# Aggregate phase: per-tile slot counts, a sort network for non-power-of-two slot counts, and the condition that selects the slots program

A Trainium2 kernel in raw Bass, reviewed for correctness before it was run.

## The reference

~~~python
import numpy as np
import jax
import jax.numpy as jnp
def _softmax(x, axis=-1):
    return jax.nn.softmax(x, axis=axis)
def _gelu(x):
    return jax.nn.gelu(x, approximate=True)
def _silu(x):
    return jax.nn.silu(x)
def _sigmoid(x):
    return jax.nn.sigmoid(x)
def _layernorm(x, axis=-1, eps=1e-05):
    m = jnp.mean(x, axis=axis, keepdims=True)
    v = jnp.var(x, axis=axis, keepdims=True)
    return (x - m) / jnp.sqrt(v + eps)
def _scatter_add(tgt, idx, src, axis=0):
    return tgt.at[idx].add(src)
def _segment_sum(src, seg, n):
    return jax.ops.segment_sum(src, seg, n)
kernel_name = 'mk_adj_preln_d2_adj_r2_d778f5'
def setup_inputs(seed: int=0):
    np.random.seed(seed)
    _w = jnp.asarray
    def _rec_inputs():
        import jax
        import jax.numpy as jnp
        _gk = jax.random.key(seed)
        x = -9.806e-05 + 1 * jax.random.normal(jax.random.fold_in(_gk, 1), (8, 1024, 64), jnp.float32)
        _w = (1.0 + jnp.arange(1024, dtype=jnp.float32)) ** (-0.5)
        _w = _w / _w.mean()
        _pij = jnp.clip(0.015625 * _w[:, None] * _w[None, :], 0.0, 1.0)
        _a = jax.random.uniform(jax.random.fold_in(_gk, 2), (8, 1024, 1024)) < _pij
        _af = _a.astype(jnp.float32)
        adj = _af
        _nm = jnp.ones((8, 1024), dtype=bool)
        nodemask = _nm
        return (x, adj, nodemask)
    x, adj, nodemask = _rec_inputs()
    def _L0_gnn_setup():
        import jax, jax.numpy as jnp
        import numpy as np
        B, N, DIM, H = (8, 512, 64, 8)
        SCALE = DIM ** (-0.5)
        key = jax.random.key(seed)
        ks = jax.random.split(key, 6)
        x = jax.random.normal(ks[0], (B, N, DIM), dtype=jnp.float32)
        adj = (jax.random.uniform(ks[1], (B, N, N)) < 0.05).astype(jnp.float32)
        W_qkv = jax.random.normal(ks[2], (3 * H * DIM, DIM), dtype=jnp.float32) * DIM ** (-0.5)
        W_proj = jax.random.normal(ks[3], (DIM, H * DIM), dtype=jnp.float32) * (H * DIM) ** (-0.5)
        b_proj = jnp.zeros((DIM,), dtype=jnp.float32)
        W_gamma = jax.random.uniform(ks[4], (2, DIM), dtype=jnp.float32) * 0.01
        b_gamma = jnp.zeros((2,), dtype=jnp.float32)
        return {'x': x, 'adj': adj, 'W_qkv': W_qkv, 'W_proj': W_proj, 'b_proj': b_proj, 'W_gamma': W_gamma, 'b_gamma': b_gamma}
    _L0_gnn_all = _L0_gnn_setup()
    _L0_gnn_in = {k: v for k, v in _L0_gnn_all.items() if k in ('W_qkv', 'W_proj', 'b_proj', 'W_gamma', 'b_gamma')}
    del _L0_gnn_all
    def _L1_gnn_setup():
        import jax, jax.numpy as jnp
        import numpy as np
        B, N, C, H = (8, 256, 64, 128)
        T, K = (10, 2)
        TAUS = (0.25, 0.5, 0.75)
        WTS = (0.25, 0.5, 0.25)
        EPS_GIN = 0.0
        AVG_DEG = 32.0
        key = jax.random.key(seed)
        ks = jax.random.split(key, 6)
        x = jax.random.normal(ks[0], (B, N, C), jnp.float32)
        u = jax.random.uniform(ks[1], (B, N, N))
        a = u < AVG_DEG / N
        adj = jnp.maximum(a, jnp.swapaxes(a, 1, 2)).astype(jnp.float32)
        mask = jax.random.bernoulli(ks[2], 0.9, (B, N))
        W1 = jax.random.normal(ks[3], (C, H), jnp.float32) / np.float32(np.sqrt(C))
        b1 = jnp.zeros((H,), jnp.float32)
        W2 = jax.random.normal(ks[4], (H, C), jnp.float32) / np.float32(np.sqrt(H))
        b2 = jnp.zeros((C,), jnp.float32)
        return {'x': x, 'adj': adj, 'mask': mask, 'W1': W1, 'b1': b1, 'W2': W2, 'b2': b2}
    _L1_gnn_all = _L1_gnn_setup()
    _L1_gnn_in = {k: v for k, v in _L1_gnn_all.items() if k in ('W1', 'b1', 'W2', 'b2')}
    del _L1_gnn_all
    return {'x': x, 'adj': adj, 'nodemask': nodemask, 'L0_gnn_W_qkv': _L0_gnn_in['W_qkv'], 'L0_gnn_W_proj': _L0_gnn_in['W_proj'], 'L0_gnn_b_proj': _L0_gnn_in['b_proj'], 'L0_gnn_W_gamma': _L0_gnn_in['W_gamma'], 'L0_gnn_b_gamma': _L0_gnn_in['b_gamma'], 'L1_gnn_W1': _L1_gnn_in['W1'], 'L1_gnn_b1': _L1_gnn_in['b1'], 'L1_gnn_W2': _L1_gnn_in['W2'], 'L1_gnn_b2': _L1_gnn_in['b2']}
def reference(x, adj, nodemask, L0_gnn_W_qkv, L0_gnn_W_proj, L0_gnn_b_proj, L0_gnn_W_gamma, L0_gnn_b_gamma, L1_gnn_W1, L1_gnn_b1, L1_gnn_W2, L1_gnn_b2):
    import jax
    import jax.numpy as jnp
    def _L0_gnn_ref(x, adj, W_qkv, W_proj, b_proj, W_gamma, b_gamma):
        import jax, jax.numpy as jnp
        import numpy as np
        B, N, DIM, H = (8, 512, 64, 8)
        SCALE = DIM ** (-0.5)
        b, n, c = x.shape
        qkv = jnp.einsum('bnc,kc->bnk', x, W_qkv)
        qkv = qkv.reshape(b, n, 3, H, DIM).transpose(0, 3, 1, 2, 4)
        q, k, v = (qkv[..., 0, :], qkv[..., 1, :], qkv[..., 2, :])
        attn = jnp.einsum('bhnd,bhmd->bhnm', q, k) * SCALE
        gamma = jnp.exp(x @ W_gamma.T + b_gamma)
        g0 = gamma[:, None, :, 0:1]
        g1 = gamma[:, None, :, 1:2]
        attn = g0 * attn + g1 * adj[:, None]
        attn = jax.nn.softmax(attn, axis=-1)
        out = jnp.einsum('bhnm,bhmd->bnhd', attn, v).reshape(b, n, H * DIM)
        return out @ W_proj.T + b_proj
    def _L1_gnn_ref(x, adj, mask, W1, b1, W2, b2):
        import jax, jax.numpy as jnp
        import numpy as np
        B, N, C, H = (8, 256, 64, 128)
        T, K = (10, 2)
        TAUS = (0.25, 0.5, 0.75)
        WTS = (0.25, 0.5, 0.25)
        EPS_GIN = 0.0
        AVG_DEG = 32.0
        Bc, Nc, Cc = x.shape
        eye = jnp.eye(Nc, dtype=bool)
        adj_ = jnp.where(eye, 1.0, adj)
        neigh = (adj_ > 0) & ~eye
        ni = neigh.astype(jnp.int32)
        rank = jnp.cumsum(ni, axis=-1) - ni
        nb = ni.sum(-1)
        skip = jnp.where(nb > T, (nb + K - 1) // K, 1)
        skip = jnp.maximum(skip, 1)
        sk = skip[:, :, None]
        rem = neigh & (sk > 1) & (rank % sk == sk - 1) & mask[:, :, None]
        rem = rem | jnp.swapaxes(rem, 1, 2)
        adj_d = jnp.where(rem, 0.0, adj_)
        nd = adj_d > 0
        vals = jnp.where(nd[..., None], x[:, None, :, :], jnp.inf)
        s = jnp.sort(vals, axis=2)
        nv = nd.sum(2)
        agg = jnp.zeros_like(x)
        for tau, w in zip(TAUS, WTS):
            pos = jnp.asarray(tau, x.dtype) * jnp.maximum(nv - 1, 0).astype(x.dtype)
            lo = jnp.floor(pos).astype(jnp.int32)
            hi = jnp.ceil(pos).astype(jnp.int32)
            frac = (pos - lo.astype(x.dtype))[..., None]
            idx_lo = jnp.broadcast_to(lo[:, :, None, None], (Bc, Nc, 1, Cc))
            idx_hi = jnp.broadcast_to(hi[:, :, None, None], (Bc, Nc, 1, Cc))
            v_lo = jnp.take_along_axis(s, idx_lo, axis=2)[:, :, 0, :]
            v_hi = jnp.take_along_axis(s, idx_hi, axis=2)[:, :, 0, :]
            agg = agg + jnp.asarray(w, x.dtype) * (v_lo + frac * (v_hi - v_lo))
        agg = jnp.where(nv[..., None] > 0, agg, 0.0)
        out = (1.0 + EPS_GIN) * x + agg
        h = jax.nn.relu(out @ W1 + b1)
        y = h @ W2 + b2
        return y * mask[..., None].astype(y.dtype)
    h = jnp.maximum(_layernorm(x, axis=-1), 0.0)
    x = x + _L0_gnn_ref(h, adj, L0_gnn_W_qkv, L0_gnn_W_proj, L0_gnn_b_proj, L0_gnn_W_gamma, L0_gnn_b_gamma)
    h = jnp.maximum(_layernorm(x, axis=-1), 0.0)
    x = x + _L1_gnn_ref(h, adj, nodemask, L1_gnn_W1, L1_gnn_b1, L1_gnn_W2, L1_gnn_b2)
    return x
_drawn_inputs = setup_inputs
def setup_inputs(seed=0):
    import zlib
    import numpy as np
    out = dict(_drawn_inputs(seed))
    spreads = {'L0_gnn_b_proj': (0.0, 0.1),
     'L0_gnn_b_gamma': (0.0, 0.8),
     'L1_gnn_b1': (0.0, 0.1),
     'L1_gnn_b2': (0.0, 0.1)}
    factors = {'L0_gnn_W_gamma': 8.0}
    for name, (base, spread) in spreads.items():
        noise = np.random.default_rng([zlib.crc32(name.encode()), seed]).standard_normal(out[name].shape)
        drawn = base * np.exp(spread * noise) if base else spread * noise
        out[name] = jnp.asarray(drawn.astype(out[name].dtype))
    for name, factor in factors.items():
        out[name] = (out[name] * factor).astype(out[name].dtype)
    return out
~~~

## The kernel before

This version passed the check below.

Parts that the change does not touch are left out, as marked.

~~~python
import concourse.bass as bass
from concourse import mybir
from contextlib import ExitStack
FP32 = mybir.dt.float32
BF16 = mybir.dt.bfloat16
FP16 = mybir.dt.float16
INT32 = mybir.dt.int32
UINT8 = mybir.dt.uint8
ALU = mybir.AluOpType
ACT = mybir.ActivationFunctionType
AX = mybir.AxisListType
P = 128
BANK = 512
class Shapes:
    def __init__(self, x, w_qkv, w1):
        self.B, self.N, self.C = x.shape
        self.T = self.N // P
        self.F = w_qkv.shape[0] // 3
        self.D = self.C
        self.H = self.F // self.D
        self.HP = self.H // 2
        self.HID = w1.shape[1]
TAUS = (0.25, 0.5, 0.75)
WTS = (0.25, 0.5, 0.25)
DEG_T = 10.0
EPS = 1e-5
# ... lines 27 to 29 left out
def layer_norm_relu(nc, x, h, tmp, mean, var, y, t):
    v = nc.vector
    G, C = x.shape[1], x.shape[2]
# ... lines 33 to 60 left out
def setup_phase(nc, S, d, sb):
    with ExitStack() as ctx:
        buf = lambda n, s, dt=FP32: ctx.enter_context(nc.sbuf_tensor(n, s, dt))
        sem = lambda n: ctx.enter_context(nc.semaphore(n))
        KT = 3 * S.F // P
# ... lines 66 to 74 left out
        ps = ctx.enter_context(nc.psum_tensor("ps_setup", [P, 8 * BANK], FP32))
# ... lines 76 to 83 left out
        def _(act):
# ... lines 85 to 95 left out
            ):
                act.dma_start(dst, src).then_inc(loaded_w, 16)
        @block.gpsimd
        def _(pool):
# ... lines 100 to 142 left out
def attention_phase(nc, S, d, sb):
    with ExitStack() as ctx:
        buf = lambda n, s, dt=FP32: ctx.enter_context(nc.sbuf_tensor(n, s, dt))
        sem = lambda n: ctx.enter_context(nc.semaphore(n))
# ... lines 147 to 165 left out
        ps = ctx.enter_context(nc.psum_tensor("ps_att", [P, 8 * BANK], FP32))
# ... lines 167 to 179 left out
        HALVES = S.N // BANK
# ... lines 181 to 183 left out
        JOBS = Q0 + S.HP * HALVES
# ... lines 185 to 187 left out
        JA, JV = n_act(JOBS - 1), n_vec(JOBS - 1)
# ... lines 189 to 208 left out
        def _(pe):
            with pe.Fori(0, S.B) as b:
                wait_alone(pe, h_ready, b + 1, passed)
                for j in range(JOBS):
# ... lines 213 to 224 left out
                    elif j < 4:
                        nc.tensor.matmul(bank(j), sb["wgam0"][:], hT[:, (j - 2) * BANK:(j - 1) * BANK],
                                         start=True, stop=True).then_inc(job_done, 1)
                    elif j == 4:
                        for k in range(S.T):
# ... lines 230 to 232 left out
                    elif j < V0 or j >= Q0:
                        pair, half = divmod(j - (K0 if j < V0 else Q0), HALVES)
                        first = S.F if j < V0 else 0
                        nc.tensor.matmul(bank(j % 8), sb["wqkvT"][:, first + pair * P:first + (pair + 1) * P],
                                         hT[:, half * BANK:(half + 1) * BANK],
                                         start=True, stop=True).then_inc(job_done, 1)
                    else:
                        k = j - V0
                        nc.tensor.matmul(bank(j % 8), hT[:, k * P:(k + 1) * P], sb["wqkvT"][:, 2 * S.F:3 * S.F],
                                         start=True, stop=True).then_inc(job_done, 1)
                def scores(n, u, h):
                    pe.wait_ge(s_read, n * S.H + h + 1)
# ... lines 245 to 251 left out
                def turn(n, h):
                    g = n * S.H + h
                    pe.wait_ge(p_done, g + 3)
                    for half in range(HALVES):
                        pe.wait_ge(t_read_a if half else t_read_v, g + 1)
                        for k in range(BANK // P):
                            c = half * BANK + k * P
# ... lines 259 to 277 left out
                def project(n):
# ... lines 279 to 282 left out
                    last.then_inc(y_done, 1)
                def tile(n, u, first=False):
                    pe.wait_ge(q_ready, n + 1)
                    scores(n, u, 0)
# ... lines 287 to 350 left out
        def _(v):
# ... lines 352 to 357 left out
            with v.Fori(0, S.B) as b:
# ... lines 359 to 399 left out
                def finish(n, i):
# ... lines 401 to 404 left out
                    nc.vector.tensor_tensor(x1, x1, y_sb[:], ALU.add).then_inc(tile_done, 1)
                def tile(i2, u, first=False):
                    i = i2 * 2 + u
                    n = b * S.T + i
                    v.wait_ge(adj_ready[u], (b * (S.T // 2) + i2) * 16 + 16)
                    nc.vector.tensor_scalar(bias_t[u][:], adj_t[u][:], g1[:, i:i + 1] if isinstance(i, int)
                                            else g1[:, bass.ds(i, 1)], None, ALU.mult).then_inc(adj_free, 1)
                    v.drain()
                    take_max(n, u, 0)
                    for h in range(S.H):
# ... lines 415 to 421 left out
                        if h == 2 and not first:
                            finish(n - 1, i - 1)
                tile(0, 0, first=True)
                tile(0, 1)
                with v.Fori(1, S.T // 2) as i2:
# ... lines 427 to 431 left out
def sort_phase(nc, S, d, sb):
    with ExitStack() as ctx:
        buf = lambda n, s, dt=FP32: ctx.enter_context(nc.sbuf_tensor(n, s, dt))
        sem = lambda n: ctx.enter_context(nc.semaphore(n))
        BP = S.B // 2
        tmp = buf("ln_tmp1", [P, S.T * S.B, S.C])
        mean, var, y, t = (buf(f"ln1_{n}", [P, S.T * S.B]) for n in ("mean", "var", "y", "t"))
        keys = [buf(f"keys{i}", [P, BP * S.N]) for i in range(2)]
        ps = ctx.enter_context(nc.psum_tensor("ps_sort", [P, 8 * BANK], FP32))
# ... lines 441 to 444 left out
        STEPS = levels * (levels + 1) // 2
        JOBS = BP * S.N // BANK
        PER = BANK // P
        @block.tensor
        def _(pe):
            pe.wait_ge(normed, 1)
            for j in range(JOBS):
                pair, first = divmod(j * PER, S.T)
                for k in range(PER):
                    last = nc.tensor.transpose(ps[:, j * BANK + k * P:j * BANK + (k + 1) * P],
                                               sb["h"][:, first + k, 2 * pair:2 * pair + 2, :]
                                               .rearrange("p b c -> p (b c)"), sb["ident"][:])
                last.then_inc(turned, 1)
# ... lines 458 to 463 left out
        def _(v):
            layer_norm_relu(nc, sb["x1"][:].rearrange("p t b c -> p (t b) c"), sb["h"][:].rearrange("p t b c -> p (t b) c"),
                            tmp[:], mean[:], var[:], y[:], t[:]).then_inc(normed, 1)
            for j in range(0, JOBS, 2):
                v.wait_ge(turned, j + 1)
                nc.vector.tensor_copy(keys[0][:, j * BANK:(j + 1) * BANK], ps[:, j * BANK:(j + 1) * BANK])
            v.wait_ge(copied_a, JOBS // 2)
            v.drain()
            src, dst = keys
            size = 2
            while size <= S.N:
                a, o = (x[:].rearrange("p (n k) -> p n k", k=size) for x in (src, dst))
                half = size // 2
                lo, hi = a[:, :, 0:half], a[:, :, size - 1:half - 1:-1]
                nc.vector.tensor_tensor(o[:, :, 0:half], lo, hi, ALU.min)
                nc.vector.tensor_tensor(o[:, :, size - 1:half - 1:-1], lo, hi, ALU.max)
                v.drain()
                src, dst = dst, src
                step = size // 4
                while step:
                    a, o = (x[:].rearrange("p (n two k) -> p n two k", two=2, k=step) for x in (src, dst))
                    nc.vector.tensor_tensor(o[:, :, 0, :], a[:, :, 0, :], a[:, :, 1, :], ALU.min)
                    nc.vector.tensor_tensor(o[:, :, 1, :], a[:, :, 0, :], a[:, :, 1, :], ALU.max)
                    v.drain()
                    src, dst = dst, src
                    step //= 2
                size *= 2
            nc.vector.tensor_copy(dst[:], src[:]).then_inc(is_sorted, 1)
        @block.sync
        def _(sp):
            sp.wait_ge(is_sorted, 1)
            for pair in range(BP):
                sp.dma_start(d["sorted"][2 * pair:2 * pair + 2].rearrange("b c n -> (b c) n"),
                             keys[(STEPS + 1) % 2][:, pair * S.N:(pair + 1) * S.N]).then_inc(stored, 16)
            sp.wait_ge(stored, 16 * BP)
SLOTS = (0, 64, 32, 32, 32, 32, 32, 32)
def thin_phase(nc, S, d, sb):
    with ExitStack() as ctx:
        buf = lambda n, s, dt=FP32: ctx.enter_context(nc.sbuf_tensor(n, s, dt))
        sem = lambda n: ctx.enter_context(nc.semaphore(n))
        Q = len(TAUS)
        adj_t = [buf(f"cadj{u}", [P, S.N]) for u in range(2)]
        keep = buf("keep", [P, S.T, S.N], BF16)
        rem = buf("rem", [P, S.T, S.N], BF16)
        rank = buf("rank", [P, S.T, S.N], FP16)
        nearT = buf("tnearT", [P, S.T, S.N], BF16)
        deg, odd, skip, first, second = (buf(n, [P, S.T]) for n in ("deg", "odd", "skip", "first", "second"))
        deg_i = buf("deg_i", [P, S.T], INT32)
        load = buf("load", [P, S.B, S.T])
        top = buf("top", [P, 1])
        top1 = buf("top1", [1, 1])
        ps = ctx.enter_context(nc.psum_tensor("ps_thin", [P, 8 * BANK], FP32))
        bank = lambda k, n=1: ps[:, k * BANK:(k + n) * BANK]
        adj_ready = [sem(f"cadj_ready{u}") for u in range(2)]
        adj_read, near_made, turned, turn_read, near_done, deg_done, deg_read, near_stored, top_done, top_turned, passed = (
# ... lines 519 to 553 left out
        def _(v):
# ... lines 555 to 557 left out
            with v.Fori(0, S.B) as b:
                for k in range(S.T):
# ... lines 560 to 564 left out
                    v.drain()
                    nc.vector.tensor_tensor_scan(rank[:, k, :], keep[:, k, :], keep[:, k, :], 0.0, ALU.add, ALU.max)
                v.drain()
                nc.vector.tensor_copy(deg[:], rank[:, :, S.N - 1])
# ... lines 569 to 582 left out
                v.drain()
                nc.vector.tensor_scalar(first[:], second[:], 0.5, None, ALU.mult)
                v.drain()
                for k in range(S.T):
                    nc.vector.tensor_scalar(rem[:, k, :], rank[:, k, :], first[:, k:k + 1], None, ALU.is_equal)
                v.drain()
                for k in range(S.T):
# ... lines 590 to 593 left out
                v.drain()
                nc.vector.tensor_tensor(keep[:], keep[:], rem[:], ALU.subtract).then_inc(near_made, 1)
                for k in range(S.T):
                    v.wait_ge(turned, b * S.T + k + 1)
# ... lines 598 to 601 left out
                    own_block = nearT[:, k, k * P:(k + 1) * P]
                    last = nc.vector.tensor_tensor(own_block, own_block, sb["ident_b"][:], ALU.max)
                last.then_inc(near_done, 1)
                v.wait_ge(deg_done, b + 1)
# ... lines 606 to 608 left out
            for k in range(S.T):
                nc.vector.tensor_scalar(load[:, :, k], degs[:, :, k], 1.0 / SLOTS[k] if SLOTS[k] else 0.0, None, ALU.mult)
            v.drain()
            nc.vector.reduce_max(top[:], load[:].rearrange("p b t -> p (b t)"), axis=AX.X).then_inc(top_done, 1)
            for q in range(Q):
                nc.vector.tensor_scalar(sb["bias"][:, :, q], sb["deg"][:], WTS[q] * TAUS[q],
                                        WTS[q] * (1.0 - TAUS[q]), ALU.mult, ALU.add)
            v.wait_ge(top_turned, 1)
            nc.vector.reduce_max(top1[:], bank(3)[0:1, 0:P], axis=AX.X)
            v.drain()
            nc.vector.tensor_scalar(sb["fits"][:], top1[:], -1.0, None, ALU.is_le)
def mlp_phase(nc, S, d, sb):
    with ExitStack() as ctx:
        buf = lambda n, s, dt=FP32: ctx.enter_context(nc.sbuf_tensor(n, s, dt))
        sem = lambda n: ctx.enter_context(nc.semaphore(n))
        mix = [buf(f"mix{w}", [P, S.T, S.C]) for w in range(2)]
        res = [buf(f"res{w}", [P, S.T, S.C]) for w in range(2)]
        mixT, hidT = buf("mixT", [S.C, S.N]), buf("hidT", [S.HID, S.N])
        ps = ctx.enter_context(nc.psum_tensor("ps_mlp", [P, 8 * BANK], FP32))
        bank = lambda k, n=1: ps[:, k * BANK:(k + n) * BANK]
        names = ("mix_ready", "mixT_done", "mixT_read", "hid_done", "hid_read", "y_done", "res_done", "mlp_passed")
        mix_ready, mixT_done, mixT_read, hid_done, hid_read, y_done, res_done, passed = (sem(n) for n in names)
# ... lines 631 to 645 left out
        def _(pe):
            with pe.Fori(0, B2) as b2:
                for w in range(2):
# ... lines 649 to 654 left out
                    for half in range(HALVES):
                        last = nc.tensor.matmul(bank(2 + half)[0:S.HID, :], sb["w1"][:],
                                                mixT[:, half * BANK:(half + 1) * BANK], start=True, stop=True)
                    last.then_inc(hid_done, 1)
                    pe.wait_ge(hid_read, b + 1)
                    for k in range(S.T):
                        last = nc.tensor.matmul(bank(4 + w)[:, k * S.C:(k + 1) * S.C], hidT[:, k * P:(k + 1) * P],
                                                sb["w2"][:], start=True, stop=True)
                    last.then_inc(y_done, 1)
        @block.scalar
# ... lines 665 to 675 left out
        def _(v):
            with v.Fori(0, B2) as b2:
                for w in range(2):
# ... lines 679 to 683 left out
                    nc.vector.tensor_tensor(res[w][:], bank(4 + w)[:, 0:S.T * S.C].rearrange("p (t c) -> p t c", c=S.C),
                                            sb["b2"][:][:, None, :].to_broadcast([P, S.T, S.C]), ALU.add)
                    v.drain()
                    nc.vector.tensor_tensor(res[w][:], res[w][:], sb["mask"][:, bass.ds(b * S.T, S.T)][:, :, None]
                                            .to_broadcast([P, S.T, S.C]), ALU.mult)
                    v.drain()
                    nc.vector.tensor_tensor(res[w][:], res[w][:], sb["x1"][:, :, bass.ds(b, 1), :]
                                            .rearrange("p t o c -> p (t o) c"), ALU.add).then_inc(res_done, 1)
def counting_program(nc, S, d, sb, B, X):
    Q, CB, HALVES = len(TAUS), 4, S.N // BANK
# ... lines 694 to 697 left out
    def sync(sp):
        with sp.Fori(0, S.B) as b:
# ... lines 700 to 702 left out
            with sp.Fori(0, S.C // 2) as c2:
                for w in range(2):
                    sp.wait_ge(X["below_done"], b * S.C + c2 * 2 + w + 1)
                    sp.dma_start(level[w][:], d["sorted"][bass.ds(b, 1), bass.ds(c2 * 2 + w, 1), :]
                                 .rearrange("o c n -> (o c) n").to_broadcast([P, S.N])).then_inc(X["level_ready"][w], 16)
    def gpsimd(pool):
        pool.sem_inc(X["below_done"], 2)
        with pool.Fori(0, S.B) as b:
            with pool.Fori(0, S.C // 2) as c2:
                for w in range(2):
# ... lines 713 to 719 left out
                    for k in range(S.T):
                        nc.gpsimd.tensor_scalar(below[w][:, k, :], level[w][:], own[w][:, k:k + 1], None, ALU.is_gt)
                    nc.gpsimd.tensor_tensor(gap[w][:, 1:], level[w][:, 1:], level[w][:, :-1], ALU.subtract)
                    nc.gpsimd.tensor_copy(gap[w][:, 0:1], level[w][:, 0:1])
                    pool.drain().then_inc(X["below_done"], 1)
# ... lines 725 to 756 left out
    def vector(v):
        v.sem_inc(X["summed"], 2 * S.T)
        v.sem_inc(X["near_free"], 1)
        with v.Fori(0, S.B) as b:
            with v.Fori(0, S.C // 2) as c2:
                for w in range(2):
                    for i in range(S.T):
                        g = (b * S.C + c2 * 2 + w) * S.T + i
                        v.wait_ge(X["ramped"], g + 1 + CB)
                        for q in range(Q):
                            last = nc.vector.scalar_tensor_tensor(
                                ramp[i % 2][:, q, :], ramp[i % 2][:, q, :], WTS[q], gap[w][:], ALU.min, ALU.mult,
                                accum_out=agg[:, i, q, bass.ds(c2 * 2 + w, 1)])
                        last.then_inc(X["summed"], 1)
# ... lines 771 to 776 left out
BIG = 2.0 ** 100
LOG = {2 ** k: k for k in range(11)}
def slots_program(nc, S, d, sb, B, X):
    Q, CB, HALVES = len(TAUS), 4, S.N // BANK
    ps = B["ps"]
    bank = lambda k, n=1: ps[:, k * BANK:(k + n) * BANK]
    level, gap, below, own, ramp, nearT = (B[n] for n in ("level", "gap", "below", "own", "ramp", "nearT"))
    order, near0, vals, tmp, hot, parts, agg0, aggs, own_bias, wts, fit = (
        B[n] for n in ("order", "near0", "vals", "tmp", "hot", "parts", "agg0", "aggs", "own_bias", "wts", "fit"))
    rest = B["rest"]
    BY_VECTOR, BY_SCALAR, BY_POOL = range(0, 1), range(1, 6), range(6, 8)
    LV = len(level)
    C4 = S.C // LV
    G = 2
    SB = BANK // S.C
    GROUPS = sum(SLOTS) // G
    BANKS = sum(SLOTS) // SB
    TILES = S.T - 1
    D1, D2 = SLOTS[1], SLOTS[2]
    CH = S.C // S.T
    GB = 4
    slots0 = lambda t, unit: 0 if isinstance(t, int) and t == 1 else D1 // unit + (t - 2) * (D2 // unit)
    group0 = lambda b, t: b * GROUPS + slots0(t, G)
    bank0 = lambda b, t: b * BANKS + slots0(t, SB)
    def sync(sp):
        with sp.Fori(0, S.B) as b:
            wait_alone(sp, X["order_read"], b * S.T + 2, X["passed"])
            wait_alone(sp, X["near0_copied"], b + 1, X["passed"])
            sp.dma_start(nearT[:].rearrange("p t n -> p (t n)"), d["near"][bass.ds(b, 1)]
                         .rearrange("o p n -> (o p) n")).then_inc(X["near_ready"], 16)
            with sp.Fori(0, C4) as c4:
                for w in range(LV):
# ... lines 809 to 813 left out
                    sp.dma_start(level[w][:, 1:], d["sorted"][bass.ds(b, 1), bass.ds(c4 * LV + w, 1), :]
                                 .rearrange("o c n -> (o c) n").to_broadcast([P, S.N])).then_inc(X["level_ready"][w], 16)
    def gpsimd(pool):
        pool.sem_inc(X["below_p"], LV)
# ... lines 818 to 820 left out
        with pool.Fori(0, S.B) as b:
            with pool.Fori(0, C4) as c4:
                for w in range(LV):
                    c = b * S.C + c4 * LV + w
                    K = BY_POOL[0]
# ... lines 826 to 834 left out
                    pool.wait_ge(X["summed"], c + 1)
                    nc.gpsimd.tensor_tensor(gap[w % 2][:], level[w][:, 1:], level[w][:, :-1], ALU.subtract)\
                        .then_inc(X["gap_made"], 1)
    def tensor(pe):
# ... lines 839 to 845 left out
                for k in range(S.T):
                    last = nc.tensor.matmul(bank(2 * w + half), near0[:, k, :],
                                            below[w][:, k, half * BANK:(half + 1) * BANK],
                                            start=(k == 0), stop=(k == S.T - 1))
            last.then_inc(X["counted"], 1)
        def gather(g0, v0, g):
            s = g * G
            pe.wait_ge(X["hot_done"], g0 + g + 1)
            if s % SB == 0:
                pe.wait_ge(X["vals_read"], v0 + s // SB + 1)
            for u in range(G):
                o = bank(GB + s // SB % 4)[:, (s % SB + u) * S.C:(s % SB + u + 1) * S.C]
                for k in range(S.T):
                    for part in range(3):
                        last = nc.tensor.matmul(o, hot[g % 2][:, u, k, :], parts[:, k, part, :],
                                                start=(k == 0 and part == 0), stop=(k == S.T - 1 and part == 2))
            last.then_inc(X["hot_used"], 1)
        def stage(b, t, groups, g0=0, v0=0):
            for j in range(CH):
                count(b * S.C + t * CH + j, j % 2)
                for g in range(groups * j // CH, groups * (j + 1) // CH):
                    gather(g0, v0, g)
        with pe.Fori(0, S.B) as b:
            pe.wait_ge(X["ramped"], b * S.C + 2)
            for k in range(S.T):
                pe.wait_ge(X["order_read"], b * S.T + k + 1)
                pe.wait_ge(X["near_ready"], b * 16 + 16)
                for half in range(HALVES):
                    for j in range(k + 1):
                        last = nc.tensor.matmul(bank(2 * (k % 2) + half), (sb["ones_b"] if j < k else sb["upto_b"])[:],
                                                nearT[:, j, half * BANK:(half + 1) * BANK],
                                                start=(j == 0), stop=(j == k))
                last.then_inc(X["order_done"], 1)
            pe.wait_ge(X["order_read"], b * S.T + S.T + 2)
            pe.wait_ge(X["near0_copied"], b + 2)
            stage(b, 0, D1 // G, group0(b, 1), bank0(b, 1))
            stage(b, 1, D2 // G, group0(b, 2), bank0(b, 2))
            with pe.Fori(2, S.T - 1) as t:
                stage(b, t, D2 // G, group0(b, t + 1), bank0(b, t + 1))
            stage(b, S.T - 1, 0)
    def scalar(act):
        act.sem_inc(X["below_a"], LV)
        act.sem_inc(X["ramped"], 2)
        act.sem_inc(X["near0_copied"], 1)
        act.sem_inc(X["vals_read"], 4)
        def compare(b, c4, w):
            c = b * S.C + c4 * LV + w
            act.wait_ge(X["counted"], c + 1)
# ... lines 894 to 898 left out
        def ramps(b, c4, w):
            c = b * S.C + c4 * LV + w
            act.wait_ge(X["counted"], c + 3)
            act.wait_ge(X["summed"], c + 1)
            for q in range(Q):
                last = nc.scalar.activation(ramp[w % 2][:, q, :], bank(2 * (w % 2), 2), ACT.Relu,
                                            bias=B["bias_b"][:, 0, q:q + 1], scale=-WTS[q])
            last.then_inc(X["ramped"], 1)
        def take(g0, v_free, k):
            act.wait_ge(X["hot_used"], g0 + (k + 1) * (SB // G) + 2)
            act.wait_ge(X["vals_free"], v_free)
            nc.scalar.copy(vals[:, k * SB * S.C:(k + 1) * SB * S.C], bank(GB + k % 4)).then_inc(X["vals_read"], 1)
        def stage(b, t, first=False, last=False):
            for j in range(CH):
                if not (last and j == CH - 1):
                    compare(b, t * (CH // LV) + (j + 1) // LV, (j + 1) % LV)
                ramps(b, t * (CH // LV) + j // LV, j % LV)
                if first:
                    take(group0(b, 1), b * TILES + 1, j)
            if not first and not last:
                for k in range(D2 // SB):
                    take(group0(b, t + 1), b * TILES + t + 1, k)
        with act.Fori(0, S.B) as b:
            act.wait_ge(X["near_ready"], b * 16 + 16)
            act.wait_ge(X["near_free"], b + 1)
            nc.scalar.copy(B["bias_b"][:], sb["bias"][:, bass.ds(b * S.T, S.T), :])
            nc.scalar.copy(near0[:], nearT[:, :, 0:P]).then_inc(X["near0_copied"], 1)
            act.wait_ge(X["bias_made"], b + 1)
            compare(b, 0, 0)
            stage(b, 0, first=True)
            stage(b, 1)
            with act.Fori(2, S.T - 1) as t:
                stage(b, t)
            stage(b, S.T - 1, last=True)
    def vector(v):
        v.sem_inc(X["below_v"], LV)
        v.sem_inc(X["summed"], 2)
        v.sem_inc(X["near_free"], 1)
        v.sem_inc(X["order_read"], 2)
        v.sem_inc(X["vals_free"], 1)
        def compare(b, c4, w):
            c = b * S.C + c4 * LV + w
            v.wait_ge(X["counted"], c + 1)
# ... lines 942 to 947 left out
        def sums(b, c4, w):
# ... lines 949 to 951 left out
            for q in range(Q):
                last = nc.vector.scalar_tensor_tensor(
                    ramp[w % 2][:, q, :], ramp[w % 2][:, q, :], WTS[q], gap[w % 2][:], ALU.min, ALU.mult,
                    accum_out=agg0[:, q, bass.ds(c4 * LV + w, 1)])
            last.then_inc(X["summed"], 1)
        def one_hot(base, t, g):
            v.wait_ge(X["hot_used"], base + g + 1)
            for u in range(G):
                last = nc.vector.tensor_scalar(hot[g % 2][:, u, :, :], order[:, :, bass.ds(t * P, P)],
                                               float(g * G + u + 1), None, ALU.is_equal)
            last.then_inc(X["hot_done"], 1)
        def between(b, t, i, n, groups, g0=0, first=False, last=False):
            for j in range(CH * i // n, CH * (i + 1) // n):
                for g in range(groups * j // CH, groups * (j + 1) // CH):
                    one_hot(g0, t + 1, g)
                if not (last and j == CH - 1):
                    compare(b, t * (CH // LV) + (j + 1) // LV, (j + 1) % LV)
                sums(b, t * (CH // LV) + j // LV, j % LV)
        def sort_stage(b, t, slots, groups=0, g0=0, last=False):
            v.wait_ge(X["vals_read"], bank0(b, t) + slots // SB + 4)
            C, E = S.C, slots * S.C
            src, dst = vals[:, 0:E], tmp[:, 0:E]
            steps, i, size = LOG[slots] * (LOG[slots] + 1) // 2, 0, 2
            while size <= slots:
                half, step = size // 2, size // 2
                while step:
                    if step == half:
                        a, o = (x.rearrange("p (n k c) -> p n k c", k=size, c=C) for x in (src, dst))
                        lo, hi = a[:, :, 0:half, :], a[:, :, size - 1:half - 1:-1, :]
                        o_lo, o_hi = o[:, :, 0:half, :], o[:, :, size - 1:half - 1:-1, :]
                    else:
                        a, o = (x.rearrange("p (n two k) -> p n two k", two=2, k=step * C) for x in (src, dst))
                        lo, hi, o_lo, o_hi = a[:, :, 0, :], a[:, :, 1, :], o[:, :, 0, :], o[:, :, 1, :]
                    nc.vector.tensor_tensor(o_lo, lo, hi, ALU.min)
                    nc.vector.tensor_tensor(o_hi, lo, hi, ALU.max)
                    between(b, t, i, steps, groups, g0, last=last)
                    v.drain()
                    src, dst = dst, src
                    step, i = step // 2, i + 1
                size *= 2
            w = wts[:, bass.ds(t, 1), 0:slots].rearrange("p o s -> p (o s)")
            nc.vector.tensor_tensor(dst.rearrange("p (s c) -> p s c", c=C), src.rearrange("p (s c) -> p s c", c=C),
                                    w[:, :, None].to_broadcast([P, slots, C]), ALU.mult)
            v.drain()
            nc.vector.reduce_sum(aggs[:, bass.ds(t, 1), :].rearrange("p o c -> p (o c)"),
                                 dst.rearrange("p (s c) -> p c s", c=C), axis=AX.X).then_inc(X["vals_free"], 1)
        for k in range(1, S.T):
            nc.vector.memset(fit[:, k:k + 1], float(SLOTS[k]))
        nc.vector.memset(fit[:, 0:1], float(D2))
        with v.Fori(0, S.B) as b:
            hb = sb["h"][:, :, bass.ds(b, 1), :].rearrange("p t o c -> p (t o) c")
            nc.vector.tensor_copy(parts[:, :, 0, :], hb)
            v.drain()
            nc.vector.tensor_tensor(rest[:], hb, parts[:, :, 0, :], ALU.subtract)
            v.drain()
            nc.vector.tensor_copy(parts[:, :, 1, :], rest[:])
            v.drain()
            nc.vector.tensor_tensor(rest[:], rest[:], parts[:, :, 1, :], ALU.subtract)
            v.drain()
            nc.vector.tensor_copy(parts[:, :, 2, :], rest[:])
            nc.vector.tensor_scalar(own_bias[:], hb, 1.0 + 2.0 ** -23, 1.0 / BIG, ALU.mult, ALU.max)
            v.drain()
            nc.vector.tensor_scalar(own_bias[:], own_bias[:], -BIG, None, ALU.mult).then_inc(X["bias_made"], 1)
            n = sb["deg"][:, bass.ds(b * S.T, S.T)]
            at, off, off2 = B["at"], B["off"], B["off2"]
            for q in range(Q):
                v.drain()
                nc.vector.tensor_scalar(at[:], n, TAUS[q] - 1.0, -TAUS[q], ALU.mult, ALU.add)
                v.drain()
                nc.vector.tensor_tensor(at[:], at[:], fit[:], ALU.add)
                v.drain()
                nc.vector.tensor_tensor(off[:], sb["slot"][:][:, None, :].to_broadcast([P, S.T, D1]),
                                        at[:][:, :, None].to_broadcast([P, S.T, D1]), ALU.subtract)
                v.drain()
                nc.vector.tensor_scalar(off2[:], off[:], -1.0, None, ALU.mult)
                v.drain()
                nc.vector.tensor_tensor(off[:], off[:], off2[:], ALU.min)
                v.drain()
                nc.vector.tensor_scalar(off[:], off[:], 1.0, 0.0, ALU.add, ALU.max)
                v.drain()
                if q == 0:
                    nc.vector.tensor_scalar(wts[:], off[:], WTS[q], None, ALU.mult)
                else:
                    nc.vector.scalar_tensor_tensor(wts[:], off[:], WTS[q], wts[:], ALU.mult, ALU.add)
            for k in range(S.T):
                v.wait_ge(X["order_done"], b * S.T + k + 1)
                nc.vector.tensor_tensor(order[:, k, :], bank(2 * (k % 2), 2), nearT[:, k, :], ALU.mult)\
                    .then_inc(X["order_read"], 1)
            v.drain()
            compare(b, 0, 0)
            between(b, 0, 0, 1, D1 // G, group0(b, 1))
            sort_stage(b, 1, D1, D2 // G, group0(b, 2))
            with v.Fori(2, S.T - 1) as t:
                sort_stage(b, t, D2, D2 // G, group0(b, t + 1))
            sort_stage(b, S.T - 1, D2, last=True)
            v.drain().then_inc(X["near_free"], 1)
            nc.vector.tensor_tensor(aggs[:, 0, :], agg0[:, 0, :], agg0[:, 1, :], ALU.add)
            v.drain()
            nc.vector.tensor_tensor(aggs[:, 0, :], aggs[:, 0, :], agg0[:, 2, :], ALU.add)
            v.drain()
            nc.vector.tensor_tensor(hb, hb, aggs[:], ALU.add)
    return dict(sync=sync, gpsimd=gpsimd, tensor=tensor, scalar=scalar, vector=vector)
def aggregate_phase(nc, S, d, sb):
    with ExitStack() as ctx:
        buf = lambda n, s, dt=FP32: ctx.enter_context(nc.sbuf_tensor(n, s, dt))
        sem = lambda n: ctx.enter_context(nc.semaphore(n))
        Q, D1 = len(TAUS), max(SLOTS)
        B = dict(
            nearT=buf("nearT", [P, S.T, S.N], BF16),
# ... lines 1061 to 1065 left out
            ps=ctx.enter_context(nc.psum_tensor("ps_agg", [P, 8 * BANK], FP32)),
        )
        counting, slots = dict(B), dict(B)
        with ExitStack() as other:
            counting["level"] = [other.enter_context(nc.sbuf_tensor(f"level{w}", [P, S.N], FP32)) for w in range(2)]
            counting["agg"] = other.enter_context(nc.sbuf_tensor("agg", [P, S.T, Q, S.C], FP32))
        slots.update(
            level=[buf(f"slevel{w}", [P, S.N + 1]) for w in range(4)],
            order=buf("order", [P, S.T, S.N], FP16),
            near0=buf("near0", [P, S.T, P], BF16),
            vals=buf("vals_s", [P, D1 * S.C]), tmp=buf("tmp_s", [P, D1 * S.C]),
            hot=[buf(f"hot{u}", [P, 2, S.T, P], BF16) for u in range(2)],
            parts=buf("parts", [P, S.T, 3, S.C], BF16), rest=buf("rest", [P, S.T, S.C]),
            agg0=buf("agg0", [P, Q, S.C]), aggs=buf("aggs", [P, S.T, S.C]),
            own_bias=buf("own_bias", [P, S.T, S.C]),
            wts=buf("wts", [P, S.T, D1]), fit=buf("fit", [P, S.T]), at=buf("at", [P, S.T]),
            off=buf("off", [P, S.T, D1]), off2=buf("off2", [P, S.T, D1]),
        )
        both = ("near_ready", "near_free", "counted", "ramped", "summed", "own_copied", "passed")
        XC = {n: sem("cnt_" + n) for n in both + ("below_done",)}
        XS = {n: sem("slt_" + n) for n in both + ("near0_copied", "gap_made", "below_p", "below_v", "below_a", "bias_made", "order_done", "order_read",
                                                  "hot_done", "hot_used", "vals_read", "vals_free")}
        XC["level_ready"] = [sem(f"cnt_level_ready{w}") for w in range(2)]
        XS["level_ready"] = [sem(f"slt_level_ready{w}") for w in range(4)]
        by_counting = counting_program(nc, S, d, sb, counting, XC)
        by_slots = slots_program(nc, S, d, sb, slots, XS)
        block = ctx.enter_context(nc.Block())
        def either(eng, name):
            fits = eng.value_load(sb["fits"][0:1, 0:1], min_val=0, max_val=1)
            with eng.If(fits > 0):
                by_slots[name](eng)
            with eng.Else():
# ... lines 1098 to 1113 left out
def build(nc, x, adj, mask, w_qkv, w_proj, b_proj, w_gamma, b_gamma, w1, b1, w2, b2, out):
    S = Shapes(x, w_qkv, w1)
    d = dict(x=x, adj=adj, mask=mask, w_qkv=w_qkv, w_proj=w_proj, b_proj=b_proj, w_gamma=w_gamma,
             b_gamma=b_gamma, w1=w1, b1=b1, w2=w2, b2=b2, out=out)
    d["near"] = nc.dram_tensor("near_adjacency", [S.B, P, S.T * S.N], BF16).ap()
    d["sorted"] = nc.dram_tensor("sorted_levels", [S.B, S.C, S.N], FP32).ap()
    with ExitStack() as ctx:
# ... lines 1121 to 1134 left out
        ):
            sb[name] = ctx.enter_context(nc.sbuf_tensor("k_" + name, shape, dt))
# ... lines 1137 to 1142 left out
_INS = ["x", "adj", "nodemask", "L0_gnn_W_qkv", "L0_gnn_W_proj", "L0_gnn_b_proj", "L0_gnn_W_gamma", "L0_gnn_b_gamma",
        "L1_gnn_W1", "L1_gnn_b1", "L1_gnn_W2", "L1_gnn_b2"]
def kernel(**inputs):
# ... lines 1146 to 1150 left out
    for name in _INS:
# ... lines 1152 to 1155 left out
        args.append(nc.dram_tensor(f"in_{name}", a.shape, mybir.dt.from_np(a.dtype), kind="ExternalInput").ap())
    shape = tuple(np.shape(inputs["x"]))
    out = nc.dram_tensor("out_x", shape, FP32, kind="ExternalOutput").ap()
# ... lines 1159 to 1162 left out
~~~

## The change

The change gives each row tile a slot count closer to its real maximum degree, `SLOTS = (0, 48, 32, 32, 24, 24, 24, 24)`, so that less gathering and sorting is done. Tiles below `ALIKE` are unrolled and the equal tail runs in a `Fori`. Slot counts of 48 and 24 are sorted by a 64- or 32-wide bitonic network whose lowest quarter is virtual padding, so the compares that touch padding are dropped. The slots program is chosen whenever every thinned degree fits its tile's slots, and the counting program stays as the fallback.

~~~diff
--- before.py
+++ after.py
@@ -495,9 +495,9 @@
             for pair in range(BP):
                 sp.dma_start(d["sorted"][2 * pair:2 * pair + 2].rearrange("b c n -> (b c) n"),
                              keys[(STEPS + 1) % 2][:, pair * S.N:(pair + 1) * S.N]).then_inc(stored, 16)
             sp.wait_ge(stored, 16 * BP)
-SLOTS = (0, 64, 32, 32, 32, 32, 32, 32)
+SLOTS = (0, 48, 32, 32, 24, 24, 24, 24)
 def thin_phase(nc, S, d, sb):
     with ExitStack() as ctx:
         buf = lambda n, s, dt=FP32: ctx.enter_context(nc.sbuf_tensor(n, s, dt))
         sem = lambda n: ctx.enter_context(nc.semaphore(n))
@@ -615,9 +615,9 @@
                                         WTS[q] * (1.0 - TAUS[q]), ALU.mult, ALU.add)
             v.wait_ge(top_turned, 1)
             nc.vector.reduce_max(top1[:], bank(3)[0:1, 0:P], axis=AX.X)
             v.drain()
-            nc.vector.tensor_scalar(sb["fits"][:], top1[:], -1.0, None, ALU.is_le)
+            nc.vector.tensor_scalar(sb["fits"][:], top1[:], 1.0, None, ALU.is_le)
 def mlp_phase(nc, S, d, sb):
     with ExitStack() as ctx:
         buf = lambda n, s, dt=FP32: ctx.enter_context(nc.sbuf_tensor(n, s, dt))
         sem = lambda n: ctx.enter_context(nc.semaphore(n))
@@ -791,12 +791,13 @@
     SB = BANK // S.C
     GROUPS = sum(SLOTS) // G
     BANKS = sum(SLOTS) // SB
     TILES = S.T - 1
-    D1, D2 = SLOTS[1], SLOTS[2]
     CH = S.C // S.T
     GB = 4
-    slots0 = lambda t, unit: 0 if isinstance(t, int) and t == 1 else D1 // unit + (t - 2) * (D2 // unit)
+    ALIKE = SLOTS.index(SLOTS[-1])
+    slots0 = lambda t, unit: (sum(SLOTS[:t]) // unit if isinstance(t, int) else
+                              sum(SLOTS[:ALIKE]) // unit + (t - ALIKE) * (SLOTS[-1] // unit))
     group0 = lambda b, t: b * GROUPS + slots0(t, G)
     bank0 = lambda b, t: b * BANKS + slots0(t, SB)
     def sync(sp):
         with sp.Fori(0, S.B) as b:
@@ -851,9 +852,9 @@
         def gather(g0, v0, g):
             s = g * G
             pe.wait_ge(X["hot_done"], g0 + g + 1)
             if s % SB == 0:
-                pe.wait_ge(X["vals_read"], v0 + s // SB + 1)
+                pe.wait_ge(X["vals_read"], v0 + 4 + max(s // SB - 3, 0))
             for u in range(G):
                 o = bank(GB + s // SB % 4)[:, (s % SB + u) * S.C:(s % SB + u + 1) * S.C]
                 for k in range(S.T):
                     for part in range(3):
@@ -877,12 +878,12 @@
                                                 start=(j == 0), stop=(j == k))
                 last.then_inc(X["order_done"], 1)
             pe.wait_ge(X["order_read"], b * S.T + S.T + 2)
             pe.wait_ge(X["near0_copied"], b + 2)
-            stage(b, 0, D1 // G, group0(b, 1), bank0(b, 1))
-            stage(b, 1, D2 // G, group0(b, 2), bank0(b, 2))
-            with pe.Fori(2, S.T - 1) as t:
-                stage(b, t, D2 // G, group0(b, t + 1), bank0(b, t + 1))
+            for t in range(ALIKE):
+                stage(b, t, SLOTS[t + 1] // G, group0(b, t + 1), bank0(b, t + 1))
+            with pe.Fori(ALIKE, S.T - 1) as t:
+                stage(b, t, SLOTS[-1] // G, group0(b, t + 1), bank0(b, t + 1))
             stage(b, S.T - 1, 0)
     def scalar(act):
         act.sem_inc(X["below_a"], LV)
         act.sem_inc(X["ramped"], 2)
@@ -907,30 +908,32 @@
         def take(g0, v_free, k):
             act.wait_ge(X["hot_used"], g0 + (k + 1) * (SB // G) + 2)
             act.wait_ge(X["vals_free"], v_free)
             nc.scalar.copy(vals[:, k * SB * S.C:(k + 1) * SB * S.C], bank(GB + k % 4)).then_inc(X["vals_read"], 1)
-        def stage(b, t, first=False, last=False):
+        def stage(b, t, slots, first=False, last=False):
+            filled = lambda j: slots // G * j // CH // (SB // G)
             for j in range(CH):
                 if not (last and j == CH - 1):
                     compare(b, t * (CH // LV) + (j + 1) // LV, (j + 1) % LV)
                 ramps(b, t * (CH // LV) + j // LV, j % LV)
                 if first:
-                    take(group0(b, 1), b * TILES + 1, j)
-            if not first and not last:
-                for k in range(D2 // SB):
+                    for k in range(filled(j), filled(j + 1)):
+                        take(group0(b, 1), b * TILES + 1, k)
+            if not first:
+                for k in range(slots // SB):
                     take(group0(b, t + 1), b * TILES + t + 1, k)
         with act.Fori(0, S.B) as b:
             act.wait_ge(X["near_ready"], b * 16 + 16)
             act.wait_ge(X["near_free"], b + 1)
             nc.scalar.copy(B["bias_b"][:], sb["bias"][:, bass.ds(b * S.T, S.T), :])
             nc.scalar.copy(near0[:], nearT[:, :, 0:P]).then_inc(X["near0_copied"], 1)
             act.wait_ge(X["bias_made"], b + 1)
             compare(b, 0, 0)
-            stage(b, 0, first=True)
-            stage(b, 1)
-            with act.Fori(2, S.T - 1) as t:
-                stage(b, t)
-            stage(b, S.T - 1, last=True)
+            for t in range(ALIKE):
+                stage(b, t, SLOTS[t + 1], first=t == 0)
+            with act.Fori(ALIKE, S.T - 1) as t:
+                stage(b, t, SLOTS[-1])
+            stage(b, S.T - 1, 0, last=True)
     def vector(v):
         v.sem_inc(X["below_v"], LV)
         v.sem_inc(X["summed"], 2)
         v.sem_inc(X["near_free"], 1)
@@ -968,37 +971,53 @@
                     compare(b, t * (CH // LV) + (j + 1) // LV, (j + 1) % LV)
                 sums(b, t * (CH // LV) + j // LV, j % LV)
         def sort_stage(b, t, slots, groups=0, g0=0, last=False):
             v.wait_ge(X["vals_read"], bank0(b, t) + slots // SB + 4)
-            C, E = S.C, slots * S.C
-            src, dst = vals[:, 0:E], tmp[:, 0:E]
-            steps, i, size = LOG[slots] * (LOG[slots] + 1) // 2, 0, 2
-            while size <= slots:
+            C = S.C
+            src, dst = vals, tmp
+            full = 1 << (slots - 1).bit_length()
+            pad = full - slots
+            steps, i, size = LOG[full] * (LOG[full] + 1) // 2, 0, 2
+            while size <= full:
                 half, step = size // 2, size // 2
                 while step:
+                    first, end = 0, slots
+                    if pad and size == full // 2:
+                        first = slots - size
+                    elif pad and size == full and step == half:
+                        end = slots - pad
+                    elif pad and size == full and step == pad:
+                        first = pad
+                    a, o = (x[:, first * C:end * C] for x in (src, dst))
                     if step == half:
-                        a, o = (x.rearrange("p (n k c) -> p n k c", k=size, c=C) for x in (src, dst))
-                        lo, hi = a[:, :, 0:half, :], a[:, :, size - 1:half - 1:-1, :]
-                        o_lo, o_hi = o[:, :, 0:half, :], o[:, :, size - 1:half - 1:-1, :]
+                        k = min(size, end - first)
+                        a, o = (x.rearrange("p (n k c) -> p n k c", k=k, c=C) for x in (a, o))
+                        lo, hi = a[:, :, 0:k // 2, :], a[:, :, k - 1:k // 2 - 1:-1, :]
+                        o_lo, o_hi = o[:, :, 0:k // 2, :], o[:, :, k - 1:k // 2 - 1:-1, :]
                     else:
-                        a, o = (x.rearrange("p (n two k) -> p n two k", two=2, k=step * C) for x in (src, dst))
+                        a, o = (x.rearrange("p (n two k) -> p n two k", two=2, k=step * C) for x in (a, o))
                         lo, hi, o_lo, o_hi = a[:, :, 0, :], a[:, :, 1, :], o[:, :, 0, :], o[:, :, 1, :]
                     nc.vector.tensor_tensor(o_lo, lo, hi, ALU.min)
                     nc.vector.tensor_tensor(o_hi, lo, hi, ALU.max)
+                    if size == full or (step == half and LOG[size] % 2):
+                        for s0, s1 in ((0, first), (end, slots)):
+                            if s0 < s1:
+                                nc.vector.tensor_copy(dst[:, s0 * C:s1 * C], src[:, s0 * C:s1 * C])
                     between(b, t, i, steps, groups, g0, last=last)
                     v.drain()
                     src, dst = dst, src
                     step, i = step // 2, i + 1
                 size *= 2
+            src, dst = src[:, 0:slots * C], dst[:, 0:slots * C]
             w = wts[:, bass.ds(t, 1), 0:slots].rearrange("p o s -> p (o s)")
             nc.vector.tensor_tensor(dst.rearrange("p (s c) -> p s c", c=C), src.rearrange("p (s c) -> p s c", c=C),
                                     w[:, :, None].to_broadcast([P, slots, C]), ALU.mult)
             v.drain()
             nc.vector.reduce_sum(aggs[:, bass.ds(t, 1), :].rearrange("p o c -> p (o c)"),
                                  dst.rearrange("p (s c) -> p c s", c=C), axis=AX.X).then_inc(X["vals_free"], 1)
         for k in range(1, S.T):
             nc.vector.memset(fit[:, k:k + 1], float(SLOTS[k]))
-        nc.vector.memset(fit[:, 0:1], float(D2))
+        nc.vector.memset(fit[:, 0:1], float(SLOTS[-1]))
         with v.Fori(0, S.B) as b:
             hb = sb["h"][:, :, bass.ds(b, 1), :].rearrange("p t o c -> p (t o) c")
             nc.vector.tensor_copy(parts[:, :, 0, :], hb)
             v.drain()
@@ -1019,10 +1038,10 @@
                 nc.vector.tensor_scalar(at[:], n, TAUS[q] - 1.0, -TAUS[q], ALU.mult, ALU.add)
                 v.drain()
                 nc.vector.tensor_tensor(at[:], at[:], fit[:], ALU.add)
                 v.drain()
-                nc.vector.tensor_tensor(off[:], sb["slot"][:][:, None, :].to_broadcast([P, S.T, D1]),
-                                        at[:][:, :, None].to_broadcast([P, S.T, D1]), ALU.subtract)
+                nc.vector.tensor_tensor(off[:], sb["slot"][:][:, None, :].to_broadcast([P, S.T, max(SLOTS)]),
+                                        at[:][:, :, None].to_broadcast([P, S.T, max(SLOTS)]), ALU.subtract)
                 v.drain()
                 nc.vector.tensor_scalar(off2[:], off[:], -1.0, None, ALU.mult)
                 v.drain()
                 nc.vector.tensor_tensor(off[:], off[:], off2[:], ALU.min)
@@ -1038,13 +1057,14 @@
                 nc.vector.tensor_tensor(order[:, k, :], bank(2 * (k % 2), 2), nearT[:, k, :], ALU.mult)\
                     .then_inc(X["order_read"], 1)
             v.drain()
             compare(b, 0, 0)
-            between(b, 0, 0, 1, D1 // G, group0(b, 1))
-            sort_stage(b, 1, D1, D2 // G, group0(b, 2))
-            with v.Fori(2, S.T - 1) as t:
-                sort_stage(b, t, D2, D2 // G, group0(b, t + 1))
-            sort_stage(b, S.T - 1, D2, last=True)
+            between(b, 0, 0, 1, SLOTS[1] // G, group0(b, 1))
+            for t in range(1, ALIKE):
+                sort_stage(b, t, SLOTS[t], SLOTS[t + 1] // G, group0(b, t + 1))
+            with v.Fori(ALIKE, S.T - 1) as t:
+                sort_stage(b, t, SLOTS[-1], SLOTS[-1] // G, group0(b, t + 1))
+            sort_stage(b, S.T - 1, SLOTS[-1], last=True)
             v.drain().then_inc(X["near_free"], 1)
             nc.vector.tensor_tensor(aggs[:, 0, :], agg0[:, 0, :], agg0[:, 1, :], ALU.add)
             v.drain()
             nc.vector.tensor_tensor(aggs[:, 0, :], aggs[:, 0, :], agg0[:, 2, :], ALU.add)
~~~

## The check

The check is the build for the chip, then a run in the instruction-level simulator with its race detector on. The run must end, and the outputs must be finite and agree with the reference within bounds. The ways it can end:

A. it passes
B. a data race: two accesses to the same memory (SBUF, PSUM or DRAM) that nothing orders, a PSUM bank conflict among them
C. a semaphore race: a wait that different increments can meet, or an increment or clear that is not ordered with a wait and can change what the wait sees
D. deadlock or hang: instructions wait on each other for ever, whether the build finds the cycle, the simulator stops, or the run times out
E. NaN or inf turns up in an output or on the way
F. wrong values: finite, but they differ from the reference by more than the check allows
G. a read of memory that was never written or still holds another tile's data, or an access out of bounds
H. the build refuses the kernel: no space, an operand or instruction that the hardware rules do not allow, or a check of the builder such as low-precision accumulation
I. the chip stops the program with an error

## The review, before the run

**What now runs.** `load` is never negative, so the old `-1.0 ... is_le` always selected counting. With `1.0` the slots program runs if the degrees fit. The earlier pass therefore says little about that program. Estimated degrees in tiles 1, 2 and 4 stay under 48, 32 and 24. If one does not, the unchanged fallback runs. `48 * fl(1/48)` rounds to 1.0, so a full tile still fits.

**Offsets.** `ALIKE` is 4, `GROUPS` 104, `BANKS` 26.
- `slots0` in banks for t=1..7 is 0, 6, 10, 14, 17, 20, 23; in groups it is 0, 24, 40, 56, 68, 80, 92.
- The integer and register forms agree from t=4 on.
- All three engines use the same `SLOTS[t + 1]` and `Fori(4, 7)`.
- Every stage has an even group count, so `hot[g % 2]` keeps its parity across stages and batches.

**`vals_read`.** It starts at 4. The takes per batch are 6+4+4+3+3·3 = 26, equal to `BANKS`. The sort waits for `bank0(b, t) + slots // SB + 4`, which means all takes of its tile.

**PSUM banks 4–7.** The bank index restarts at each stage while stages now hold 6, 4 or 3 banks, so the old rolling wait would be wrong. The new wait is `v0 + 4 + max(s // SB - 3, 0)`. For bank index 0..3 it means every take of the previous stage is done. For index 4 and 5 it means takes 0 and 1 of this stage are done. No bank is written while ScalarE reads it, which matters because the Trainium skill (PSUM — Partial Sum Buffer) says such collisions are not arbitrated. Matmul groups inside one bank run one after another, so clearing the bits at `start` harms nothing.

**Deadlock in stage 0.** PE runs three gathers per j. `filled(j)` is 0,0,1,2,3,3,4,5,6, so takes 0..5 fall at j=1,2,3,5,6,7, after their 4(k+1) gathers. Gather 16 (j=5) needs take 0, issued at j=1. Gather 20 (j=6) needs take 1, issued at j=2. There is no cycle.

**Deadlock in later stages.** These have at most four banks, so no gather waits on a take of its own stage. The takes come after all `ramps` and wait for `vals_free` from `sort_stage(t)`, which needs none of these takes. Seven sorts per batch match `b * TILES + t + 1`. The last stage passes 0 slots and takes nothing.

**Sort network, 48 slots.** Think of 16 minus-infinity values in front.
- Sizes 2–16 cover three blocks of 16.
- Size 32 works on [16,48).
- The size-64 flip leaves the top 16 alone and flips [0,32): `end = slots - pad`, `k = 32`.
- Step 16 pairs only [16,32) with [32,48): `first = pad`. Steps 8..1 cover all 48.

**Ping-pong of skipped ranges.** Size 32 takes five steps, and the head is copied at the first one, so both buffers hold it. For 24 slots, size 16 takes four steps, so the untouched head is again in `src` and needs no copy. At `size == full` the skipped tail or head is copied in its own step. The copies are disjoint from the min/max outputs and precede `v.drain()`.

**`vals` reuse.** There are 21 or 15 steps, both odd, so the product lands in `vals`. `reduce_sum` reads it and only then raises `vals_free`; takes write after that.

**Same-engine order.** Each step ends in a drain before the swapped buffers are read, so dependent vector operations are separated.

**Shapes.** `vals` and `tmp` are 48·64 wide, six full takes. `wts` and `off` use `max(SLOTS)`. The declaration of `sb["slot"]` is not shown and must follow `SLOTS` too.

**Weights.** For tiles 1 to 7 `fit` holds the tile's slot count, so `at` equals slots − n + τ(n−1). Empty slots are zeros, and `h` is non-negative after the ReLU, so zeros sort first without changing the interpolated values.

**Least trusted place.** The skipped-range copies in `sort_stage` are the subtlest edit, but both sizes work out. What remains is the slots code outside the listing, such as the level reload waits, which the previous run did not execute.

A 83%, B 4%, C 1%, D 4%, E 1%, F 4%, G 1%, H 2%, I 0%.
Forecast: A

## The result

The version passed the check.

## Which parts matter

Each of these was run through the same check:

- the change without its part at lines 499 to 619 (from `SLOTS = (0, 64, 32, 32, 32, 32, 32, 32)`) of the kernel before: passed the check

## Why

The full change passed. The change without its part at lines 499 to 619 passed too. That run keeps the old `SLOTS` and the test `top1[:], -1.0, None, ALU.is_le`. `load` is a non-negative degree times a non-negative factor, so the test is false and `either` takes `counting_program`. The second run therefore shows that the remaining edits build with the old power-of-two counts, for which `pad` is 0 and no skipped range arises. It does not show that they execute correctly.

**Which program ran in the full version.** With `1.0` the slots program runs if the degrees fit. From the reference, the expected raw degree is about 16 times the row weight: about 23 at row 128, 16 at row 256 and 12 at row 512. The limits there are 48, 32 and 24, so a fit is likely. The maximum degree is not printed, so the branch taken is inferred. What follows is a reading of the slots program.

**Offsets.** `ALIKE` is 4. Bank offsets for tiles 1 to 7 are 0, 6, 10, 14, 17, 20 and 23, with a total of 26. Takes per batch are 6+4+4+3+3·3 = 26. The integer and register forms of `slots0` agree from tile 4. The old formula, kept for the bank offsets with the new counts, would give tile 5 the offset 18 instead of 17. PE's first gather for tile 5 would then wait for a `vals_read` of 18+4 = 22 while only 4+17 = 21 increments precede it. The next take needs that tile's gathers, so both would stop (not run).

**Takes in stage 0.** `filled` spreads six takes over j = 1, 2, 3, 5, 6 and 7, and each follows its last gather in PE's order. The old one-take-per-j rule would issue takes 6 and 7. Take 6 would slice columns 3072 to 3584 of a `vals` that is 48·64 = 3072 wide (not run).

**PSUM banks 4 to 7.** Before the first gather of a later stage, PE waits on `hot_done`. VectorE makes those one-hots inside `sort_stage`, after `v.wait_ge(X["vals_read"], bank0(b, t) + slots // SB + 4)`, so every take of the previous stage is already done. The first stage of a batch follows the previous batch's last sort in the same way. The new `v0 + 4 + max(s // SB - 3, 0)` says this directly for the first four banks. For banks 4 and 5 of the 48-slot stage it equals the old wait, +5 and +6. Whether the old wait would also have passed is not run.

**Skipped ranges in the sort.** For 48 slots, size 32 works on [16,48) in five steps, so the untouched head must be in both buffers. `LOG[size] % 2` copies it at the first step. For 24 slots, size 16 takes four steps and the source returns to the buffer that holds the head, so no copy is needed. At `size == full` each skipped tail or head is copied in its own step. Dropping the copy that the parity test adds at size 32 for 48 slots would leave an odd number of swaps with an uncopied head: stale slots left by an earlier step would enter the next merge (not run).

**Network.** With virtual minus-infinity padding in front, the size-64 flip acts on [0,32). Step 16 pairs [16,32) with [32,48). Steps 8 to 1 cover all slots. The step counts 21 and 15 are odd, so the product lands in `vals`, and `reduce_sum` raises `vals_free` only after reading it.

**Values.** Empty slots hold zero and `h` is non-negative after the ReLU, so zeros sort to the front. For tiles 1 to 7, the ones that are sorted, `fit` holds the tile's own count, so the weights index from the right place.

The evidence does not settle the left-out slots code, nor any single edit inside the slots program, since no run removes one alone.

## On a chip

The Trainium skill (PSUM — Partial Sum Buffer) says that a chip does not arbitrate a PSUM bank collision but reports an error and may return wrong data, so banks 4 to 7 depend on the semaphore chain read above from the code. Nothing shown is a run on a chip, and nothing shown gives the speed there.

## The review in hindsight

The forecast was right. The decisive steps were the count of takes against `bank0`, the placement of takes by `filled(j)` against PE's gathers, and the parity argument for the skipped ranges. Together these cover the edits most able to hang the kernel or corrupt values. The remark that the old `-1.0` test always selected counting was also right, and it explains how little the earlier pass says about the slots program.

One step is too strong: "so the old rolling wait would be wrong". It looked at `vals_read` alone. The gather first waits on `hot_done`, and the one-hots behind it follow `sort_stage`'s wait for all takes of the previous tile. For bank index 3 to 5 the old and new waits are equal, and for 0 to 2 that chain already orders the accesses. Reading `one_hot` inside `between` would have shown this.

The review also said that the degrees stay under the limits without giving the numbers. The branch choice rests on them. It did note that the fallback covers the other case, so the forecast did not depend on it.

## What to carry to other kernels

When a constant chooses between two programs at run time, work out which one a passing run executed before counting that pass as evidence: here the run with the old test forces the counting program and only builds the other. When equal tile sizes become unequal, recompute every offset and wait total per tile, in both the integer and the register form. When steps of a ping-pong sort skip a range, count the swaps to see whether the untouched part must be copied.
